# A change to a kernel

A Trainium2 kernel in raw Bass. Each change is traced through the code before it is run; then its result is given, and at the end why.

## The inputs

The reference program's inputs, by name, type and shape:

~~~text
L0_attn_x: float32 [16, 256, 128]
L0_attn_w_attn: float32 [128, 384]
L0_attn_b_attn: float32 [384]
L0_attn_w_proj: float32 [128, 128]
L0_attn_b_proj: float32 [128]
L0_ffn_router_w: float32 [128, 8]
L0_ffn_router_b: float32 [8]
L0_ffn_w1: float32 [8, 128, 1024]
L0_ffn_b1: float32 [8, 1024]
L0_ffn_w2: float32 [8, 512, 128]
L0_ffn_b2: float32 [8, 128]
L1_attn_Wq: float32 [128, 128]
L1_attn_Wk: float32 [128, 128]
L1_attn_Wv: float32 [128, 128]
L1_attn_Wo: float32 [128, 128]
L1_attn_gn_weight: float32 [128]
L1_attn_gn_bias: float32 [128]
L1_ffn_wqkv: float32 [2, 128, 1536]
L1_ffn_q_scale: float32 [2, 64]
L1_ffn_k_scale: float32 [2, 64]
L1_ffn_wo: float32 [2, 512, 128]
L1_ffn_ln_g: float32 [2, 128]
L1_ffn_ln_b: float32 [2, 128]
L1_ffn_w1: float32 [2, 128, 682]
L1_ffn_b1: float32 [2, 682]
L1_ffn_w2: float32 [2, 341, 128]
L1_ffn_b2: float32 [2, 128]
~~~

## The kernel

This version passes the check below. Parts that the changes do not touch are left out, as marked.

~~~python
import numpy as np
from contextlib import ExitStack
from dataclasses import dataclass
from typing import Callable
import concourse.bass as bass
from concourse import mybir
F32 = mybir.dt.float32
BF16 = mybir.dt.bfloat16
ACT = mybir.ActivationFunctionType
ALU = mybir.AluOpType
AX = mybir.AxisListType
P = 128
B, T = 16, 256
# ... lines 14 to 66 left out
def runs(u, total):
    return not isinstance(u, int) or 0 <= u < total
def is_first(u):
    return isinstance(u, int) and u == 0
def at_least(u, n):
    return not isinstance(u, int) or u >= n
def local_attention(nc, g, sem, room, layer, prev, turn=0, load_table=True, tail=None, head=None):
# ... lines 74 to 77 left out
    v_ps, ol = g.bank[2][:, 0:T], (g.bank[2][:, T:2 * T], g.bank[6][:, 0:T])
    s_ps, s_pair, ls = (g.bank[3], g.bank[4]), g.bank_pair3[:, :, 0:T], g.bank_pair3[:, :, T:T + 2]
    sq, t1, t2, t3, ss, lnn, rn, qk, v, hT = (room[x] for x in ("sq", "t1", "t2", "t3", "ss", "lnn", "rn", "qk", "v", "hT"))
    nm, rl, pr, pt, o0, oT = (room[x] for x in ("nm", "rl", "pr", "pt", "o0", "oT"))
    h_zero, proj_ready, sq_ready = sem("h_zero"), sem("proj_ready"), sem("sq_ready")
    h_there = [sem(f"h_there{k}") for k in range(2)]
    rotated, summed, ss_ready, ln_ready, rn_ready = sem("rotated"), sem("summed"), sem("ss_ready"), sem("ln_ready"), sem("rn_ready")
    scaled, turned, qk_ready, s_ready, nm_ready = sem("scaled"), sem("turned"), sem("qk_ready"), sem("s_ready"), sem("nm_ready")
    p_ready, rl_ready, normed, ptp_ready, pt_ready = sem("p_ready"), sem("rl_ready"), sem("normed"), sem("ptp_ready"), sem("pt_ready")
    vp_ready, v_ready, ol_ready, o0_ready, o_ready = sem("vp_ready"), sem("v_ready"), sem("ol_ready"), sem("o0_ready"), sem("o_ready")
    wo_ready, z_ready, masked = sem("wo_ready"), sem("z_ready"), sem("masked")
    mm = nc.tensor.matmul
    def tokens(x, b):
        return x[:, ds(b * T, T)] if not isinstance(b, int) else x[:, b * T:(b + 1) * T]
# ... lines 92 to 105 left out
    def sync(sp):
        for b in range(B):
            z, h = tokens(g.z, b), hT[:, b % 2, :]
# ... lines 109 to 114 left out
    def tensor_body(pe, i, only=None):
        for s, b, k, j in steps(i):
# ... lines 117 to 135 left out
            if runs(u, U):
# ... lines 137 to 139 left out
                for w, q0, spans in ((0, 0, ((0, 0, WIN),)), (1, LD, ((0, 0, P),)), (0, P, ((P, P, WIN), (P + WIN, WIN, WIN))), (1, P + LD, ((P, P, P),))):
                    for col, k0, n in spans:
                        for h in range(2):
                            r = slice(h * LD, (h + 1) * LD)
                            ins = mm(s_ps[h][w * WIN:(w + 1) * WIN, col:col + n], qk[r, j % 2, q0:q0 + WIN], qk[r, j % 2, T + k0:T + k0 + n],
                                     start=False, stop=True, skip_group_check=True)
                ins.then_inc(s_ready, 1)
            u = s - 4
            if runs(u, U):
# ... lines 149 to 155 left out
                for spans in (((0, P, 0), (0, P + WIN, 0)), ((P, P, 1), (P + WIN, WIN, 1))):
                    for r, (q0, n, tile) in enumerate(spans):
                        rows = slice(r * WIN, (r + 1) * WIN)
                        for h in range(2):
                            ins = mm(ol[r][h * LD:(h + 1) * LD, q0:q0 + n], v[rows, j, tile, h * LD:(h + 1) * LD], pt[rows, j % 2, h, q0:q0 + n],
                                     start=(q0 == 0), stop=True, skip_group_check=True)
                ins.then_inc(ol_ready, 1)
# ... lines 163 to 172 left out
            if runs(u, U):
# ... lines 174 to 178 left out
                for h in range(2):
                    for t in range(2):
                        ins = nc.tensor.transpose(pt_ps[:, h * T + t * P:h * T + (t + 1) * P], pr[:, (j - 3) % 2, h, t * P:(t + 1) * P], g.ident32)
# ... lines 182 to 193 left out
            if runs(u, U):
# ... lines 195 to 202 left out
                ins.then_inc(turned, 1)
# ... lines 204 to 206 left out
    def gpsimd(pool):
        def body(i):
            for s, b, k, j in steps(i):
                u = s - 3
                if runs(u, U):
                    pool.wait_ge(rl_ready, S0 + u + 1)
                    x = pr[:, (j - 3) % 2, :, :].rearrange("p h (t n) -> p (h t) n", t=2)
                    pool.tensor_tensor(x, x, rl[:, (j - 3) % 2, :, :].rearrange("p h t -> p (h t)").unsqueeze(2).to_broadcast([P, 4, P]), ALU.mult).then_inc(normed, 1)
                u = s - 1
                if runs(u, U):
# ... lines 217 to 219 left out
                    pool.tensor_tensor(x, x, rn[:, (j - 1) % 2, :].unsqueeze(2).to_broadcast([P, 8, LD]), ALU.mult).then_inc(scaled, 1)
                if runs(s, U):
                    pool.wait_ge(rotated, S0 + s + 1)
                    if at_least(s, 2):
                        pool.wait_ge(turned, S0 + s - 1)
# ... lines 225 to 231 left out
    def scalar_body(act, i, only=None):
        for s, b, k, j in steps(i):
            u = s - 2
            if only is None and runs(u, U):
                act.wait_ge(turned, S0 + u + 1)
                if at_least(u, 2):
                    act.wait_ge(s_ready, S0 + u - 1)
                act.activation(qk[:, j % 2, :], qkT_ps, ACT.Copy).then_inc(qk_ready, 1)
            u = s - 4
            if only is None and runs(u, U):
                act.wait_ge(ptp_ready, S0 + u + 1)
                if at_least(u, 2):
                    act.wait_ge(ol_ready, S0 + u - 1)
                act.activation(pt[:, j % 2, :, :].rearrange("p h n -> p (h n)"), pt_ps, ACT.Copy).then_inc(pt_ready, 1)
# ... lines 246 to 261 left out
            if runs(u, U):
                act.wait_ge(ol_ready, S0 + u + 1)
                if at_least(u, 2):
                    act.wait_ge(o_ready, S0 + u - 1)
                act.activation(o0[:, j % 2, :], ol[0], ACT.Copy).then_inc(o0_ready, 1)
            u = s - 2
            if runs(u, U):
# ... lines 269 to 271 left out
                for h in range(2):
                    for t in range(2):
                        ins = act.activation(pr[:, j % 2, h, t * P:(t + 1) * P], s_ps[h][:, t * P:(t + 1) * P], ACT.Exp,
                                             bias=nm[:, j % 2, h, t:t + 1], accum_out=ls[:, h, t:t + 1])
                ins.then_inc(p_ready, 1)
            if runs(s, U):
                act.wait_ge(vp_ready, S0 + s + 1)
                if at_least(s, 4):
                    act.wait_ge(ol_ready, S0 + s - 3)
                act.activation(v[:, j, :, :].rearrange("p a b -> p (a b)"), v_ps, ACT.Copy).then_inc(v_ready, 1)
# ... lines 282 to 286 left out
    band = g.band_q.unsqueeze(1).to_broadcast([P, 2, BAND])
    def vector_body(dve, i, only=None):
        for s, b, k, j in steps(i):
            u = s - 3
            if only is None and runs(u, U):
                dve.wait_ge(p_ready, S0 + u + 1)
# ... lines 293 to 307 left out
            if only is None and j == 1 and runs(b - 2, B):
                dve.wait_ge(wo_ready, S0 + CH * (b - 1))
                z = tokens(g.z, b - 2)
                dve.tensor_tensor(z, z_ps, z, ALU.add).then_inc(z_ready, 1)
            u = s - 2
            if only is None and runs(u, U):
                dve.wait_ge(s_ready, S0 + u + 1)
                dve.tensor_reduce(nm[:, j % 2, :, :], s_pair.rearrange("p h (t n) -> p h t n", t=2), AX.X, ALU.max, negate=True).then_inc(nm_ready, 1)
            if begins(s, only):
# ... lines 317 to 321 left out
                dve.tensor_tensor(t1[:, j % 2, :], qk_ps, tab[:, 0, :], ALU.mult)
                halves = lambda x: x.rearrange("p (m a e) -> p m a e", m=8, a=2)
                dve.tensor_tensor(halves(t2[:, j % 2, :]), halves(qk_ps)[:, :, ::-1, :], halves(tab[:, 1, :]), ALU.mult).then_inc(rotated, 1)
# ... lines 325 to 327 left out
            if runs(u, U):
# ... lines 329 to 331 left out
                dve.tensor_tensor(oT[:, j % 2, :], ol[1], o0[:, j % 2, :], ALU.add).then_inc(o_ready, 1)
# ... lines 333 to 341 left out
    def free(eng, bank):
        last = (rotated, qk_ready, o_ready, rl_ready, rl_ready, pt_ready, o_ready, z_ready)
        eng.wait_ge(last[bank], B0 + B if bank == 7 else S0 + U)
# ... lines 345 to 349 left out
def constants():
# ... lines 351 to 386 left out
    seen = np.triu(np.ones((P, P)))
    f["tri_01"] = np.concatenate([seen, seen], 1)
# ... lines 389 to 401 left out
def layer_norm(nc, g, sem, room, src, dst, center, mean, shift=False, gain=None, bias=None, load=None, prev=None, load_table=True, turn=0, shifted=0, gained=0, feed=None, banks=((0, 1, 2, 3), (4, 5)), within=None, then=None):
# ... lines 403 to 409 left out
    h_zero, h_low, h_ready, c_ready, sq_ready = sem("h_zero"), sem("h_low"), sem("h_ready"), sem("c_ready"), sem("sq_ready")
    var_ready, ln_ready, r_ready, normed_ready, done = sem("var_ready"), sem("ln_ready"), sem("r_ready"), sem("normed_ready"), sem("done")
# ... lines 412 to 492 left out
    def vector_step(dve, u):
# ... lines 494 to 496 left out
        dve.tensor_tensor(part(dst, u), cb[u % NB], rstd[:, u % NB, :], ALU.mult).then_inc(normed_ready, 1)
        if gain is not None:
            dve.wait_ge(normed_ready, S0 + u + 1)
            dve.tensor_scalar(part(dst, u), part(dst, u), gain, bias, ALU.mult, ALU.add).then_inc(done, 1)
# ... lines 501 to 510 left out
        for (engine, at), ks in within["when"].items():
# ... lines 512 to 516 left out
        if bank in banks[0]:
            eng.wait_ge(normed_ready, S0 + U - NB + banks[0].index(bank) + 1)
        elif bank in banks[1]:
# ... lines 520 to 525 left out
def gated_ffn(nc, g, sem, room, layer, last, prev, turn=0, then=None):
# ... lines 527 to 532 left out
    up_ready, gl_ready, y_ready, down_ready, z_ready, x_ready = (sem(x) for x in ("up_ready", "gl_ready", "y_ready", "down_ready", "z_ready", "x_ready"))
# ... lines 534 to 540 left out
    def tensor(pe):
        def body(i):
            for j in range(2):
                s = 2 * i + j
                if runs(s, U):
                    prev.there(pe, s)
                    for c, (c0, n) in enumerate(HCH):
# ... lines 548 to 554 left out
                        for half in range(2):
                            ins = nc.tensor.matmul(bank(s, c, half)[0:n], w1[:, half * HID + c0:half * HID + c0 + n], part(g.hn, s), start=True, stop=True)
# ... lines 557 to 582 left out
    def vector(dve):
        def body(i):
            for j in range(2):
                s = 2 * i + j
                if runs(s, U):
                    for c, (c0, n) in enumerate(HCH):
# ... lines 589 to 591 left out
                        dve.scalar_tensor_tensor(y[0:n, j, c, :], bank(s, c, 0)[0:n], b1[0:n, c:c + 1], gl[0:n, c, :], ALU.add, ALU.mult).then_inc(y_ready, 1)
# ... lines 593 to 595 left out
                if runs(u, U):
                    dve.wait_ge(down_ready, S0 + u + 1)
                    dve.scalar_tensor_tensor(part(g.z, u), g.bank[down_bank[1 - j]], b2, part(g.z, u), ALU.add, ALU.add).then_inc(z_ready, 1)
                    if last:
                        dve.wait_ge(z_ready, S0 + u + 1)
                        dve.scalar_tensor_tensor(part(g.x, u), part(g.z, u), 0.5, part(g.x, u), ALU.mult, ALU.add).then_inc(x_ready, 1)
        rounds(dve, 2, U // 2 - 1, 2, body)
    def there(eng, s):
        eng.wait_ge(*((x_ready, turn // 2 * U + s + 1) if last else (z_ready, S0 + s + 1)))
    def free(eng, bank):
        if bank in down_bank:
# ... lines 607 to 610 left out
def carve(space, shapes, at=0):
# ... lines 612 to 626 left out
def layers(nc, g, begin, late, l0_tab, r1_tab, x_out, stored):
    W = 2 * T
    with ExitStack() as ctx:
# ... lines 630 to 642 left out
        att = dict(sq=[2, 2 * T], t1=[2, 2 * T], t2=[2, 2 * T], t3=[2, 2 * T], ss=[2, 8], lnn=[2, 8], rn=[2, 8], qk=[2, 2 * T], v=[CH, 2, P],
                   nm=[2, 2, 2], rl=[2, 2, 2], pr=[2, 2, T], pt=[2, 2, T], o0=[2, T], oT=[2, T], hT=[2, T], y=[2, len(HCH), W])
# ... lines 645 to 653 left out
        scratch, at = carve(space, moe)
        g.moe_room = scratch["room"]
        norm_room, at = carve(space, norm)
        ss_room, at = carve(space, small, at)
        assert at <= end
        ss_room.update(carve(space, dict(pr=[4, 2, TRI]))[0])
        behind, at = carve(g.big_rest, {**norm, "gl": [len(HCH), W]})
# ... lines 661 to 666 left out
        def half(prev, n, feed):
# ... lines 668 to 670 left out
            for l in range(2):
                tail = dict(when=IN_TAIL)
                out.append(local_attention(nc, g, of("att"), room, l, out[-1], turn=2 * n + l, load_table=False, tail=tail, head=heads[l]))
                out.append(layer_norm(nc, g, of("norm"), room, g.z, g.hn, g.center, g.mean, shift=True, gain=g.l1_gain[:, l:l + 1], bias=g.l1_bias[:, l:l + 1],
# ... lines 675 to 679 left out
        stages.append(layer_norm(nc, g, of("norm"), norm_room, g.x, g.hn, g.center, g.mean, prev=collected, feed=collected, turn=0))
# ... lines 681 to 686 left out
        stages.append(layer_norm(nc, g, of("norm"), room, g.x, g.hn, g.center, g.mean, prev=stages[-1], turn=4))
        stages.append(retention(nc, g, of("ret"), re_room, g.r1_w.rearrange("p (n c) -> p n c", n=3), r1_tab, stages[-1],
                                lambda pool: attended.there(pool, B // 2 - 1)))
        stages.append(layer_norm(nc, g, of("norm"), room, g.hn, g.hn, g.head_center, g.head_mean, gain=g.r1_gain, bias=g.r1_bias,
# ... lines 691 to 701 left out
def project_residual(nc, g, sem, w, bias, banks, prev, turn):
    W = 2 * T
    S0 = turn * (N // W)
    out_ready, x_ready = sem("out_ready"), sem("x_ready")
    def part(x, s):
        return x[:, s * W:(s + 1) * W]
    def tensor(pe, s):
# ... lines 709 to 713 left out
        nc.tensor.matmul(g.bank[banks[s % 2]], w, part(g.hn, s), start=True, stop=True).then_inc(out_ready, 1)
    def vector(dve, s):
        dve.wait_ge(out_ready, S0 + s + 1)
# ... lines 717 to 723 left out
        if bank in banks:
# ... lines 725 to 731 left out
def small_head_softmax(nc, g, sem, room, w, tab, bias, prev, room_free):
    U = B * EACH
    SLOTS = 4
    head_ps, ol = g.bank[0], g.bank[1][:, 0:T]
    s_ps = ((g.bank[2], g.bank[3]), (g.bank[4], g.bank[5]))
    s_pair = (g.bank_pair2, g.bank_pair4)
    pt_ps = (g.bank[6], g.bank[7])
    hT, xb, turn, qk, qz, vm, nm, ls, rl, pr = (room[x] for x in ("hT", "xb", "turn", "qk", "qz", "vm", "nm", "ls", "rl", "pr"))
    pt = g.z[:, 0:SLOTS * 2 * TRI].rearrange("p (s h n) -> p s h n", s=SLOTS, h=2)
    t1, t2 = (g.z[:, 8 * TRI + n * 2 * T:8 * TRI + (n + 1) * 2 * T] for n in range(2))
    names = ("v_zero", "h_ready", "proj_ready", "xb_ready", "vp_ready", "v_ready", "swapped", "turned", "qk_ready", "qz_ready",
             "s_ready", "nm_ready", "p_ready", "rl_ready", "normed", "pt_ready", "pt_low", "pt_high", "pv_ready", "out_ready")
    (v_zero, h_ready, proj_ready, xb_ready, vp_ready, v_ready, swapped, turned, qk_ready, qz_ready,
     s_ready, nm_ready, p_ready, rl_ready, normed, pt_ready, pt_low, pt_high, pv_ready, out_ready) = (sem(x) for x in names)
    mm = nc.tensor.matmul
    def tokens(x, b):
        return x[:, ds(b * T, T)] if not isinstance(b, int) else x[:, b * T:(b + 1) * T]
# ... lines 749 to 757 left out
    def tensor(pe):
        def project(b):
# ... lines 760 to 766 left out
            for n in range(2):
                ins = mm(head_ps[:, n * T:(n + 1) * T], w[:, n, :], tokens(g.hn, b), start=(n == 0), stop=(n == 1), skip_group_check=True)
# ... lines 769 to 775 left out
        def body(i):
            for s, b, k, e in steps(i):
                if runs(s, U):
                    jj, bank = e // 2, s_ps[e % 2]
                    if e % 2 == 0:
                        pe.wait_ge(qz_ready, 4 * b + jj + 1)
# ... lines 782 to 784 left out
                    if at_least(s, 2):
                        pe.wait_ge(p_ready, s - 1)
                    for n in range(2):
                        mm(bank[n].rearrange("p (a n) -> p a n", a=4)[:, 0:4:2, :], g.ident[:, :], g.tri_q.unsqueeze(1).to_broadcast([P, 2, P]),
                           start=True, stop=False, skip_group_check=True)
                    for t, cols in ((0, slice(0, P)), (1, slice(P, TRI))):
                        for n in range(2):
                            q = 2 * (e % 2) + n
                            r = slice(32 * q, 32 * q + 32)
                            ins = mm(bank[n][:, cols], qz[r, k, jj, t * P:(t + 1) * P], qk[r, k, T:T + (t + 1) * P], start=False, stop=(t == 1), skip_group_check=True)
                    ins.then_inc(s_ready, 1)
# ... lines 796 to 801 left out
                if runs(u, U):
# ... lines 803 to 810 left out
                    for h in range(2):
                        for c in range(3):
                            ins = nc.tensor.transpose(pt_ps[h][:, c * P:(c + 1) * P], pr[:, ee % SLOTS, h, c * P:(c + 1) * P], g.ident32)
                    ins.then_inc(pt_ready, 1)
                u = s - 5
                if e % 2 and runs(u, U):
                    kk, ee = place(k, e, 5)
                    jj = ee // 2
                    pe.wait_ge(pt_low, u + 2)
                    pe.wait_ge(pt_high, u + 2)
                    if ee == 0:
# ... lines 822 to 824 left out
                        if at_least(b, 1):
                            pe.wait_ge(out_ready, b)
                    for q0, col, n, kt in ((0, 0, T, 0), (P, T, P, 1)):
                        for q in range(4):
                            cs = slice(32 * q, 32 * q + 32)
                            ins = mm(ol[cs, q0:q0 + n], vm[:, kk, kt, jj * P + 32 * q:jj * P + 32 * q + 32], pt[:, (ee + q // 2) % SLOTS, q % 2, col:col + n],
                                     start=(jj == 0 and kt == 0), stop=(jj == 3 and kt == 1), skip_group_check=True)
                    ins.then_inc(pv_ready, 1)
# ... lines 833 to 835 left out
    def gpsimd(pool):
        def carry(b):
# ... lines 838 to 843 left out
            pool.tensor_copy(hT[:, :], tokens(g.hn, b)).then_inc(h_ready, 1)
            pool.wait_ge(h_ready, b + 1)
        def total(b, k):
            pool.wait_ge(turned, b + 1)
            if at_least(b, 2):
                pool.wait_ge(s_ready, EACH * (b - 1))
            pool.tensor_tensor(qk[:, k, :], t1[:, :], t2[:, :], ALU.add).then_inc(qk_ready, 1)
            pool.wait_ge(qk_ready, b + 1)
        def body(i):
            for s, b, k, e in steps(i):
                u = s - 1
                if runs(u, U):
                    kk, ee = place(k, e, 1)
                    pool.wait_ge(rl_ready, u + 1)
                    for t, (c0, c1) in enumerate(((0, P), (P, TRI))):
                        x = pr[:, ee % SLOTS, :, c0:c1]
                        ins = pool.tensor_tensor(x, x, rl[:, ee % 2, t, :].unsqueeze(2).to_broadcast([P, 2, c1 - c0]), ALU.mult)
# ... lines 861 to 872 left out
    def scalar(act):
        act.wait_ge(v_zero, 1)
        def biased(b):
            act.wait_ge(proj_ready, b + 1)
            if at_least(b, 1):
                act.wait_ge(turned, b)
# ... lines 879 to 882 left out
        def values(b, k):
            act.wait_ge(vp_ready, b + 1)
            if at_least(b, 2):
                act.wait_ge(pv_ready, 4 * (b - 1))
            for kt in range(2):
                dst = vm[:, k, kt, :].rearrange("p (j x) -> p j x", j=4)[:, :, 0:P].rearrange("p j (g y) -> p j g y", g=4)[:, :, :, 0:SD]
                src = head_ps[:, kt * P:(kt + 1) * P].rearrange("p (g j d) -> p j g d", g=4, j=4)
                ins = act.activation(dst, src, ACT.Copy)
            ins.then_inc(v_ready, 1)
        def body(i):
            for s, b, k, e in steps(i):
                u = s - 1
                if runs(u, U):
# ... lines 896 to 899 left out
                    for t, (c0, c1) in enumerate(((0, P), (P, TRI))):
                        for h in range(2):
                            ins = act.activation(pr[:, ee % SLOTS, h, c0:c1], s_ps[ee % 2][h][:, c0:c1], ACT.Exp,
                                                 bias=nm[:, ee % 2, t, h:h + 1], accum_out=ls[:, ee % 2, t, h:h + 1])
                    ins.then_inc(p_ready, 1)
# ... lines 905 to 909 left out
                if e == 4 and runs(b - 1, B):
                    act.wait_ge(pv_ready, 4 * b)
                    act.activation(tokens(g.hn, b - 1), ol, ACT.Identity, bias=bias[:, 2:3]).then_inc(out_ready, 1)
                u = s - 3
                if runs(u, U):
                    kk, ee = place(k, e, 3)
                    act.wait_ge(pt_ready, u + 1)
                    if at_least(u, 4):
                        act.wait_ge(pv_ready, 4 * of(b, e, 3) + ee // 2 - 1)
                    act.activation(pt[:, ee % SLOTS, 1, :], pt_ps[1][:, 0:TRI], ACT.Copy).then_inc(pt_high, 1)
# ... lines 920 to 922 left out
    def vector(dve):
        def cosines(b):
# ... lines 925 to 927 left out
            dve.tensor_tensor(t1, xb[:, :], tab[:, 0, :], ALU.mult)
        def swap(b):
            dve.stream_shuffle(turn[:, :], xb[:, :], [lane ^ 1 for lane in range(32)]).then_inc(swapped, 1)
        def sines(b):
            dve.wait_ge(swapped, b + 1)
            dve.tensor_tensor(t2, turn[:, :], tab[:, 1, :], ALU.mult).then_inc(turned, 1)
        def queries(b, k, jj):
            dve.wait_ge(qk_ready, b + 1)
            if at_least(b, 2):
                dve.wait_ge(s_ready, EACH * (b - 1))
            dve.tensor_scalar(qz[:, k, jj, :], qk[:, k, 0:T], g.own8[:, jj:jj + 1], None, ALU.mult).then_inc(qz_ready, 1)
        def body(i):
            for s, b, k, e in steps(i):
                if runs(s, U):
                    dve.wait_ge(s_ready, s + 1)
                    if at_least(s, 2):
                        dve.wait_ge(p_ready, s - 1)
                    dve.tensor_reduce(nm[:, e % 2, 0, :], s_pair[e % 2][:, :, 0:P], AX.X, ALU.max, negate=True)
                    dve.tensor_reduce(nm[:, e % 2, 1, :], s_pair[e % 2][:, :, P:TRI], AX.X, ALU.max, negate=True).then_inc(nm_ready, 1)
                u = s - 1
                if runs(u, U):
                    kk, ee = place(k, e, 1)
                    dve.wait_ge(p_ready, u + 1)
                    if at_least(u, 2):
                        dve.wait_ge(normed, u - 1)
                    dve.reciprocal(rl[:, ee % 2, :, :], ls[:, ee % 2, :, :]).then_inc(rl_ready, 1)
                u = s - 3
                if runs(u, U):
                    kk, ee = place(k, e, 3)
                    dve.wait_ge(pt_ready, u + 1)
                    if at_least(u, 4):
                        dve.wait_ge(pv_ready, 4 * of(b, e, 3) + ee // 2 - 1)
                    dve.tensor_copy(pt[:, ee % SLOTS, 0, :], pt_ps[0][:, 0:TRI]).then_inc(pt_low, 1)
                if e == 0 and runs(b, B) and at_least(b, 1):
                    queries(b, k, 3)
                if runs(b + 1, B):
                    if e == 1:
                        cosines(b + 1)
                    if e == 2:
                        swap(b + 1)
                    if e == 3:
                        sines(b + 1)
                    if e >= 5:
                        queries(b + 1, 1 - k, e - 5)
        cosines(0)
        swap(0)
        sines(0)
        for jj in range(4):
            queries(0, 0, jj)
        rounds(dve, 1, B // 2 - 1, 2, body)
    def there(eng, s):
        eng.wait_ge(out_ready, 2 * s + 2)
    def free(eng, bank):
        last = ((turned, B), (out_ready, B), (p_ready, U), (p_ready, U), (p_ready, U), (p_ready, U), (pt_low, U), (pt_high, U))
        eng.wait_ge(*last[bank])
    return Stage(sync=nothing, tensor=tensor, scalar=scalar, vector=vector, gpsimd=gpsimd, there=there, free=free)
def retention(nc, g, sem, room, w, tab, prev, room_free):
# ... lines 985 to 998 stand in the diff
    def steps(i):
        for k in range(2):
            for r in range(ROUNDS):
                yield 2 * (2 * i + k) + r, 2 * i + k, k, r
    def tensor(pe):
        def project(b):
            if at_least(b, 1):
                pe.wait_ge(turned, b)
            if is_first(b):
                prev.there(pe, 0)
                prev.free(pe, 0)
            if isinstance(b, int) and b == 2:
                prev.there(pe, B // 2 - 1)
            for n in range(2):
                ins = mm(head_ps[:, n * T:(n + 1) * T], w[:, n, :], tokens(g.hn, b), start=(n == 0), stop=(n == 1), skip_group_check=True)
            ins.then_inc(proj_ready, 1)
        def values(b):
            pe.wait_ge(h_ready, b + 1)
            if is_first(b):
                prev.free(pe, 1)
            if at_least(b, 1):
                pe.wait_ge(st_ready, b)
            for t in range(2):
                ins = mm(v_ps[:, t * P:(t + 1) * P], hT[:, t * P:(t + 1) * P], w[:, 2, :], start=(t == 0), stop=(t == 1), skip_group_check=True)
            ins.then_inc(vp_ready, 1)
        def keys_by_token(b, k):
            pe.wait_ge(qk_ready, b + 1)
            pe.wait_ge(v_ready, b + 1)
            nc.tensor.transpose(kt_ps, qk[:, k, T:T + P], g.ident32).then_inc(ktp_ready, 1)
        def state(b):
            pe.wait_ge(kt_ready, b + 1)
            mm(st_ps, kt[:, :], vn[:, :], start=True, stop=True).then_inc(stp_ready, 1)
        def body(i):
            for s, b, k, r in steps(i):
                if r == 0 and runs(b, B):
                    keys_by_token(b, k)
                if runs(b, B):
                    pe.wait_ge(kz_ready, 4 * b + 2 * r + 2)
                    if is_first(s):
                        for bank in range(3, 7):
# ... lines 1039 to 1044 stand in the diff
                            for q in range(4):
                                rs = slice(32 * q, 32 * q + 32)
                                ins = mm(s_ps[q][:, cs], kz[rs, k, 2 * r + jl, t * P:(t + 1) * P], qk[rs, k, t * P:(t + 1) * P],
                                         start=(jl == 0 and t == 0), stop=(jl == 1 and t == 1), skip_group_check=True)
                    ins.then_inc(s_ready, 1)
                if r == 1 and runs(b + 1, B):
                    values(b + 1)
# ... lines 1052 to 1057 stand in the diff
                            prev.free(pe, (2, 7)[bb])
                        if at_least(bb, 2):
                            pe.wait_ge(out_ready, bb - 1)
                    for jl in range(2):
                        jj = 2 * rr + jl
                        for t in range(2):
                            for q in range(4):
                                ins = mm(ol[kk][32 * q:32 * q + 32, t * P:(t + 1) * P], vm[:, kk, t, jj * P + 32 * q:jj * P + 32 * q + 32],
                                         pr[:, rr, jl, q, t * P:(t + 1) * P], start=(jj == 0 and t == 0), stop=False, skip_group_check=True)
                        ins.then_inc(pv_ready, 1)
                    if rr == 1:
                        pe.wait_ge(st_ready, bb + 1)
                        mm(ol[kk][:, P:T], st[:, kk, :], qk[:, kk, P:T], start=False, stop=True, skip_group_check=True).then_inc(ol_ready, 1)
                if r == 0 and runs(b, B):
                    state(b)
                if r == 0 and runs(b + 2, B):
                    project(b + 2)
        project(0)
        values(0)
        project(1)
        rounds(pe, 1, B // 2 - 1, 2, body)
    def gpsimd(pool):
        def carry(b):
            if at_least(b, 1):
                pool.wait_ge(vp_ready, b)
            if is_first(b):
                prev.there(pool, 0)
            if isinstance(b, int) and b == 2:
                prev.there(pool, B // 2 - 1)
            pool.tensor_copy(hT[:, :], tokens(g.hn, b)).then_inc(h_ready, 1)
            pool.wait_ge(h_ready, b + 1)
        def rotate(b, k):
            pool.wait_ge(turned, b + 1)
            pool.tensor_tensor(t2[:, :], turn[:, :], tab[:, 1, :], ALU.mult).then_inc(t2_ready, 1)
            pool.wait_ge(t2_ready, b + 1)
            if at_least(b, 2):
# ... lines 1094 to 1105 stand in the diff
        carry(0)
        rotate(0, 0)
        rounds(pool, 1, B // 2 - 1, 1, body)
    def scalar(act):
        def values(b, k):
            act.wait_ge(vp_ready, b + 1)
            if at_least(b, 2):
                act.wait_ge(pv_ready, 4 * (b - 1))
            for t in range(2):
                dst = vm[:, k, t, :].rearrange("p (j x) -> p j x", j=4)[:, :, 0:P].rearrange("p j (g y) -> p j g y", g=4)[:, :, :, 0:SD]
                src = v_ps[:, t * P:(t + 1) * P].rearrange("p (g j d) -> p j g d", g=4, j=4)
                act.activation(dst, src, ACT.Copy)
            act.activation(vn[:, :], v_ps[:, 0:P], ACT.Copy).then_inc(v_ready, 1)
        def keys(b, k, jj):
            act.wait_ge(qk_ready, b + 1)
            if at_least(b, 2):
                act.wait_ge(s_ready, ROUNDS * (b - 1))
            act.activation(kz[:, k, jj, :], qk[:, k, T:2 * T], ACT.Copy, scale=g.own8[:, jj:jj + 1]).then_inc(kz_ready, 1)
        def keys_by_token(b):
            act.wait_ge(ktp_ready, b + 1)
# ... lines 1126 to 1144 stand in the diff
            keys(0, 0, jj)
        rounds(act, 1, B // 2 - 1, 2, body)
    def vector(dve):
        def rotate(b):
            dve.wait_ge(proj_ready, b + 1)
            if at_least(b, 1):
                dve.wait_ge(qk_ready, b)
            dve.tensor_tensor(t1[:, :], head_ps, tab[:, 0, :], ALU.mult)
            dve.stream_shuffle(turn[:, :], head_ps, [lane ^ 4 for lane in range(32)]).then_inc(turned, 1)
        def state(b, k):
            dve.wait_ge(stp_ready, b + 1)
            if at_least(b, 2):
                dve.wait_ge(ol_ready, b - 1)
            dve.scalar_tensor_tensor(st[:, k, :], st_ps, float(SD), g.head_mean, ALU.mult, ALU.mult).then_inc(st_ready, 1)
        def body(i):
            for s, b, k, r in steps(i):
                if runs(b, B):
                    dve.wait_ge(s_ready, s + 1)
# ... lines 1163 to 1169 stand in the diff
                    rotate(b + 2)
        rotate(0)
        rotate(1)
        rounds(dve, 1, B // 2 - 1, 2, body)
# ... lines 1174 to 1180 stand in the diff
TILES = N // P
REGION = N + P
BLOCKS = TILES + EX - 1
def norm_and_route(nc, g, sem, sb, turn, begin=None, feed=None):
    W = 2 * T
    U = N // W
    PER = W // P
    NB = 3
    GROUPS = ((0, 1), (1, 2), (2, 4), (4, 6), (6, 8))
    ends_with = {u1 - 1: n for n, (u0, u1) in enumerate(GROUPS)}
    MOST = PER * max(u1 - u0 for u0, u1 in GROUPS)
    I32 = mybir.dt.int32
    S0, G0, ONE = (turn - 1) * U, (turn - 1) * len(GROUPS), turn - 1
    FED = (3, 6, 8)
    loads, spare_rows, arrived, rest_there = begin if begin is not None else (None, None, None, nothing)
    sq, lnv, rstd = sb("sq", [P, 4, W]), sb("lnv", [P, 2, W]), sb("rstd", [P, 4, W])
    logit, score = sb("logit", [P, MOST, EX]), sb("score", [P, MOST, EX])
    top, top2 = sb("top", [P, MOST]), sb("top2", [P, MOST])
    onehot = sb("onehot", [P, TILES, EX], BF16)
    count = sb("count", [P, MOST, EX])
    taken = sb("taken", [P, len(GROUPS) + 1, EX])
    added = sb("added", [P, EX])
    total = sb("total", [P, MOST, EX])
    pos = sb("pos", [P, MOST])
    full, full_i = sb("full", [P, EX]), sb("full_i", [P, EX], I32)
    ends = [sb(f"ends{k}", [P, EX]) for k in range(2)]
    owner, owned, row = sb("owner", [P, BLOCKS, EX]), sb("owned", [P, BLOCKS]), sb("row", [P, BLOCKS])
    stop = sb("stop", [P, EX], I32)
    xt = g.moe_room[:, 0:TILES * (P + 1)].rearrange("p (t c) -> p t c", c=P + 1)
    names = ("c_ready", "sq_ready", "var_ready", "ln_ready", "r_ready", "normed_ready", "xt_ps", "xt_ready", "logits_ready", "logged",
             "onehot_ready", "taken_ready", "rank_ready", "rank_read", "place_ready", "stop_ps", "stop_ready", "id_ready", "step", "table_ready")
    (c_ready, sq_ready, var_ready, ln_ready, r_ready, normed_ready, xt_ps, xt_ready, logits_ready, logged,
     onehot_ready, taken_ready, rank_ready, rank_read, place_ready, stop_ps, stop_ready, id_ready, step, table_ready) = (sem(x) for x in names)
    cb, vb = g.bank[0:NB], g.bank[NB:NB + 2]
    lg_ps, rank_ps = (g.bank[k][:, 0:MOST * EX].rearrange("p (t e) -> p t e", e=EX) for k in (5, 6))
    xt_bank = g.bank[7]
    def part(x, s):
        return x[:, s * W:(s + 1) * W]
    def sync(sp):
        if begin is not None:
            loads(sp)
        sp.wait_ge(stop_ready, ONE + 1)
        for e in range(EX):
            at = sp.value_load(stop[0:1, e:e + 1], min_val=0, max_val=EX * REGION)
            sp.dma_start(g.sorted_x[ds(at, P), :], g.spare_rows[:, e, :]).then_inc(g.spared, 16)
        sp.wait_ge(g.spared, 16 * (EX * turn + 1))
    def tensor(pe):
        mm = nc.tensor.matmul
        for s in range(U + 5):
# ... lines 1230 to 1250 left out
            if 0 <= u < U:
# ... lines 1252 to 1260 left out
                for k in range(PER):
                    t = PER * u + k
                    ins = nc.tensor.transpose(xt_bank[:, k * P:(k + 1) * P], g.hn[:, t * P:(t + 1) * P], g.ident32)
# ... lines 1264 to 1267 left out
                for k in range(PER):
                    t = PER * u + k
                    at = t - PER * GROUPS[n][0]
                    ins = mm(lg_ps[:, at, :], g.hn[:, t * P:(t + 1) * P], g.router_w, start=True, stop=True, skip_group_check=True)
                ins.then_inc(logits_ready, 1)
            n = ends_with.get(s - 4)
            if n is not None:
# ... lines 1275 to 1280 left out
                mm(rank_ps[:, 0:k, :], g.ones, taken[:, n, :].unsqueeze(1).to_broadcast([P, k, EX]), start=True, stop=False, skip_group_check=True)
# ... lines 1282 to 1288 left out
    def scalar(act):
        if begin is not None:
            act.preload_act_table_set(LN_EXP)
        for s in range(U + 4):
            u = s - 4
            if u >= 0:
                act.wait_ge(xt_ps, S0 + u + 1)
                act.activation(xt[:, PER * u:PER * (u + 1), 0:P], xt_bank.rearrange("p (t c) -> p t c", t=PER), ACT.Copy).then_inc(xt_ready, 1)
# ... lines 1297 to 1312 left out
    def vector(dve):
# ... lines 1314 to 1318 left out
        def choose(n):
# ... lines 1320 to 1322 left out
            each = lambda x: x.unsqueeze(1).to_broadcast([P, k, EX])
            one = lambda x: x.unsqueeze(2).to_broadcast([P, k, EX])
# ... lines 1325 to 1330 left out
            link(dve.tensor_tensor(sc, sc, each(g.down8), ALU.mult))
# ... lines 1332 to 1337 left out
        def place(n):
# ... lines 1339 to 1342 left out
            dve.tensor_tensor(total[:, 0:k, :], rank_ps[:, 0:k, :], onehot[:, t0:t1, :], ALU.mult).then_inc(rank_read, 1)
# ... lines 1344 to 1347 left out
        for s in range(U + 5):
# ... lines 1349 to 1352 left out
            if 0 <= u < U:
                dve.wait_ge(r_ready, S0 + u + 1)
                dve.tensor_tensor(part(g.hn, u), cb[u % NB], rstd[:, u % 4, :], ALU.mult).then_inc(normed_ready, 1)
# ... lines 1356 to 1363 left out
        each = lambda x: x.unsqueeze(1).to_broadcast([P, BLOCKS, EX])
        one = lambda x: x.unsqueeze(2).to_broadcast([P, BLOCKS, EX])
        dve.wait_ge(stop_ps, ONE + 1)
        dve.tensor_copy(stop[:, :], rank_ps[:, 0, :]).then_inc(stop_ready, 1)
        link(dve.scalar_tensor_tensor(full[:, :], g.region, -float(P), rank_ps[:, 0, :], ALU.mult, ALU.add))
# ... lines 1369 to 1383 left out
        link(dve.tensor_scalar(full[:, :], full[:, :], -1.0, float(REGION // P), ALU.mult, ALU.add))
        link(dve.tensor_tensor(owner[:, :, :], owner[:, :, :], each(full[:, :]), ALU.mult))
        link(dve.reduce_sum(row[:, :], owner[:, :, :], AX.X))
        link(dve.tensor_tensor(row[:, :], row[:, :], g.block_of, ALU.add))
        link(dve.tensor_scalar(row[:, :], row[:, :], float(P), None, ALU.mult))
# ... lines 1389 to 1403 left out
def experts(nc, g, sem, turn, prev):
# ... lines 1405 to 1409 left out
    room, at = {}, 0
# ... lines 1411 to 1415 left out
    xb_ready = [sem(f"xb_ready{k}") for k in range(DEEP)]
    stored = g.scattered
    in_turn = [len(range(k, BLOCKS, DEEP)) for k in range(DEEP)]
    names = ("xT_ps", "xT_ready", "up_staged", "down_staged", "g_ready", "a_ready", "sg_ready", "y_ready", "down_ready", "out_ready", "id_ready")
    xT_ps, xT_ready, up_staged, down_staged, g_ready, a_ready, sg_ready, y_ready, down_ready, out_ready, id_ready = (sem(x) for x in names)
# ... lines 1421 to 1437 left out
    def gpsimd(pool):
# ... lines 1439 to 1441 left out
        for s in range(BLOCKS + 4):
# ... lines 1443 to 1449 left out
            if u >= 0:
                pool.wait_ge(id_ready, S0 + u + 1)
                pool.wait_ge(out_ready, S0 + u + 1)
                pool.indirect_dma_start(out=g.token_y, out_offset=bass.IndirectOffsetOnAxis(ap=ids[:, u:u + 1], axis=0),
                                        in_=out[:, u % DEEP, :], in_offset=None).then_inc(stored[u % DEEP], 16)
    def tensor(pe):
# ... lines 1456 to 1461 left out
        for s in range(BLOCKS + 2):
# ... lines 1463 to 1478 left out
            if u >= 0:
                pe.wait_ge(down_staged, S0 + u + 1)
                pe.wait_ge(y_ready, S0 + u + 1)
                if u >= 2:
                    pe.wait_ge(out_ready, S0 + u - 1)
# ... lines 1484 to 1486 left out
    def scalar(act):
        for s in range(BLOCKS + 1):
            if s < BLOCKS:
# ... lines 1490 to 1492 left out
                act.activation(xT[:, s % 2, :], g.bank[0][:, 0:P], ACT.Copy).then_inc(xT_ready, 1)
# ... lines 1494 to 1502 left out
    def vector(dve):
        if turn == 1:
            dve.wait_ge(g.early_there, 16)
        for s in range(BLOCKS + 3):
            u, m = s - 3, (s - 3) % 2
            if u >= 0:
# ... lines 1509 to 1511 left out
                dve.tensor_tensor(out[:, u % DEEP, :], down_ps[m][:, 0:P], w_down[m][:, FH:DOWN], ALU.add).then_inc(out_ready, 1)
            u, m = s - 1, (s - 1) % 2
            if 0 <= u < BLOCKS:
                e = expert_of(dve, u)
                if u >= 2:
                    dve.wait_ge(out_ready, S0 + u - 1)
# ... lines 1518 to 1520 left out
                for c in range(WC):
                    cs = slice(c * P, (c + 1) * P)
                    ins = dve.scalar_tensor_tensor(y[:, m, cs], a_ps[m][:, cs], w_up[m][:, 2 * FH + c:2 * FH + c + 1], sg[:, m, cs], ALU.add, ALU.mult)
# ... lines 1524 to 1531 left out
def collect(nc, g, sem, turn, prev):
# ... lines 1533 to 1536 left out
    turned, x_ready = sem("turned"), sem("x_ready")
# ... lines 1538 to 1542 left out
    def tensor(pe, q):
# ... lines 1544 to 1548 left out
        ins.then_inc(turned, 1)
    def vector(dve, q):
        dve.wait_ge(turned, S0 + q + 1)
        x = g.x[:, q * 4 * P:(q + 1) * 4 * P]
        dve.scalar_tensor_tensor(x, g.bank[banks[q % 2]], 0.5, x, ALU.mult, ALU.add).then_inc(x_ready, 1)
# ... lines 1554 to 1556 left out
        if bank in banks:
# ... lines 1558 to 1565 left out
    out, at = {}, 0
# ... lines 1567 to 1574 left out
def program(nc, x_in, common_in, early_in, late_in, const_in, const16_in, x_out):
    f, b = constants()
    f, b = ({k: v.shape[1] for k, v in c.items()} for c in (f, b))
    with ExitStack() as ctx:
# ... lines 1579 to 1582 left out
        big = sb("big", [P, max(n_early, n_late)])
        c32, c16 = split_columns(cf, f), split_columns(cb, b)
        w = {**split_columns(wt, sizes(COMMON)), **split_columns(big, sizes(EARLY)), **split_columns(big, sizes(LATE))}
        g = Shared()
        g.center = c32["center"]
        g.mean = c32["mean"]
        g.ones = c32["ones"]
        g.tiny = c32["tiny"]
        g.l1_base = c32["l1_base"]
        g.l0_tab = c32["l0_tab"]
        g.r1_tab = c32["r1_tab"]
        g.head_center = c32["head_center"]
        g.head_mean = c32["head_mean"]
        g.before, g.ones16 = c16["before"], c16["ones16"]
        g.region = c32["region"]
        g.ident32 = c32["ident32"]
        g.tri_01 = c32["tri_01"]
        g.down8 = c32["down8"]
        g.own8 = c32["own8"]
        g.row_of = c32["row_of"]
        g.spare = c32["spare"]
        g.block_of = c32["block_of"]
        g.ident = c16["ident"]
        g.tri_q = c16["tri_q"]
        g.band_q = c16["band_q"]
        g.router_w = w["router_w"]
        g.router_b = w["router_b"]
        g.l0_w1 = w["l0_w1"]
        g.l0_w2 = w["l0_w2"]
        g.l0_w = w["l0_w"]
        g.l0_qkv_b = w["l0_qkv_b"]
        g.l0_wp = w["l0_wp"]
        g.l0_bp = w["l0_bp"]
        g.r1_w = w["r1_w"]
        g.r1_wo = w["r1_wo"]
        g.r1_gain = w["r1_gain"]
        g.r1_bias = w["r1_bias"]
        g.l1_w = w["l1_w"]
        g.l1_wo = w["l1_wo"]
        g.l1_s = w["l1_s"]
        g.l1_gain = w["l1_gain"]
        g.l1_bias = w["l1_bias"]
        g.l1_w1 = w["l1_w1"]
        g.l1_b1 = w["l1_b1"]
        g.l1_w2 = w["l1_w2"]
        g.l1_b2 = w["l1_b2"]
# ... lines 1629 to 1635 stand in the diff
        tabs = sb("tabs", [P, 2, 2, 2 * T])
        l0_tab, r1_tab = (x.rearrange("p (a n) -> p a n", a=2) for x in (g.l0_tab, g.r1_tab))
        base = g.l1_base.rearrange("p (a t n d) -> p a t n d", a=2, t=2, n=2)
        g.big_rest = big[:, n_late:]
        g.l1_wqkv = [g.l1_w[:, l * 3 * CH * P:(l + 1) * 3 * CH * P].rearrange("p (n c k) -> p n c k", n=3, c=CH) for l in range(2)]
        g.l1_wo = [g.l1_wo[:, l * CH * P:(l + 1) * CH * P].rearrange("p (c k) -> p c k", c=CH) for l in range(2)]
        g.l1_tab = [tabs[:, l] for l in range(2)]
        g.l1_w1 = [g.l1_w1[:, l * 2 * HID:(l + 1) * 2 * HID] for l in range(2)]
        g.l1_b1 = [g.l1_b1[:, l * 6:(l + 1) * 6] for l in range(2)]
        g.l1_w2 = [g.l1_w2[:, l * 3 * P:(l + 1) * 3 * P].rearrange("p (c k) -> p c k", c=3) for l in range(2)]
        g.l1_b2 = [g.l1_b2[:, l:l + 1] for l in range(2)]
        g.sorted_x = nc.dram_tensor("sorted_x", (EX * REGION + (EX - 1) * P, P + 1), F32, kind="Internal").ap()
        g.token_y = nc.dram_tensor("token_y", (N + (2 * EX - 1) * P, P), F32, kind="Internal").ap()
        g.spared = ctx.enter_context(nc.semaphore("spared"))
        HEAD = sum(f[k] for k in FIRST)
        head_there, loaded, zeroed, named = (ctx.enter_context(nc.semaphore(x)) for x in ("head_there", "loaded", "zeroed", "named"))
        x_there = [ctx.enter_context(nc.semaphore(f"x_there{q}")) for q in range(4)]
        g.early_there, g.tabled = (ctx.enter_context(nc.semaphore(x)) for x in ("early_there", "tabled"))
        def first_loads(sp):
            sp.dma_start(cf[:, 0:HEAD], const_in[:, 0:HEAD]).then_inc(head_there, 16)
            for q in range(4):
                sp.dma_start(g.x[:, q * N // 4:(q + 1) * N // 4], x_in[:, q * N // 4:(q + 1) * N // 4]).then_inc(x_there[q], 16)
            sp.dma_start(wt[:, :], common_in).then_inc(loaded, 16)
            sp.dma_start(cf[:, HEAD:], const_in[:, HEAD:]).then_inc(loaded, 16)
            sp.dma_start(cb[:, :], const16_in).then_inc(loaded, 16)
            sp.dma_start(big[:, 0:n_early], early_in).then_inc(g.early_there, 16)
            sp.wait_ge(named, 1)
            sp.dma_start(g.sorted_x[EX * REGION:, :].rearrange("(k p) c -> p k c", p=P), g.spare_rows[:, EX:, :]).then_inc(g.spared, 16)
        def spare_rows(pool):
            pool.memset(g.spare_rows[:, :, :], 0.0).then_inc(zeroed, 1)
            pool.wait_ge(zeroed, 1)
            pool.wait_ge(loaded, 48)
            pool.tensor_copy(g.spare_rows[:, :, P].bitcast(mybir.dt.uint32), g.spare).then_inc(named, 1)
            pool.wait_ge(named, 1)
        def rest_there(eng):
            eng.wait_ge(loaded, 48)
        def arrived(pe, s):
            if s == 0:
                pe.wait_ge(head_there, 16)
            if s % 2 == 0:
                pe.wait_ge(x_there[s // 2], 16)
        def scaled_tabs(pool):
            pool.wait_ge(g.early_there, 16)
            for l in range(2):
                for a in range(2):
                    for n in range(2):
                        at = ((l * 2 + a) * 2 + n) * LD
                        out = tabs[:, l, a].rearrange("p (t n h d) -> p t n h d", t=2, n=2, h=2)[:, :, n]
                        once = base[:, a, :, n, :].unsqueeze(2).to_broadcast([P, 2, 2, LD])
                        by = g.l1_s[:, at:at + LD].unsqueeze(1).unsqueeze(1).to_broadcast([P, 2, 2, LD])
                        pool.tensor_tensor(out, once, by, ALU.mult).then_inc(g.tabled, 1)
# ... lines 1687 to 1694 left out
def lay_out(x):
# ... lines 1696 to 1738 left out
    for name, keys in (("common", COMMON), ("early", EARLY), ("late", LATE)):
        out[name] = np.ascontiguousarray(np.concatenate([w[k].reshape(P, -1) for k in keys], 1))
# ... lines 1741 to 1754 left out
~~~

## The check

Each version is built for the chip and then run in the instruction-level simulator with its race detector on. The run must end, and the outputs must be finite and agree with the reference within bounds. A version can fail by a data race, a semaphore race, a deadlock, NaN or inf, wrong values, a read of memory that it has not written, or a refusal by the build. The simulator fills memory that was never written with NaN and refuses most reads of bytes that still belong to an earlier tile.

## Change 1, to the kernel above

~~~diff
--- before.py
+++ after.py
@@ -985,14 +985,14 @@
     ROUNDS = 2
     head_ps, side_ps = g.bank[0], g.bank[1]
     v_ps, kt_ps, st_ps = side_ps[:, 0:T], side_ps[:, T:T + P], side_ps[:, T + P:2 * T]
-    s_ps = g.bank[3:7]
+    s_ps, s_ps_last = g.bank[3:7], g.bank[6]
     ol = (g.bank[2], g.bank[7])
     hT, turn, qk, kz, vm, vn, kt, st, t1, t2 = (room[x] for x in ("hT", "turn", "qk", "kz", "vm", "vn", "kt", "st", "t1", "t2"))
     pr = g.z[:, :].rearrange("p (r j q n) -> p r j q n", r=ROUNDS, j=2, q=4)
     names = ("v_zero", "h_ready", "proj_ready", "vp_ready", "v_ready", "turned", "t2_ready", "qk_ready", "kz_ready", "ktp_ready", "kt_ready",
-             "stp_ready", "st_ready", "s_ready", "p_ready", "pv_ready", "ol_ready", "out_ready")
+             "stp_ready", "st_ready", "s_ready", "p_ready", "last_there", "p_last", "pv_ready", "ol_ready", "out_ready")
     (v_zero, h_ready, proj_ready, vp_ready, v_ready, turned, t2_ready, qk_ready, kz_ready, ktp_ready, kt_ready,
-     stp_ready, st_ready, s_ready, p_ready, pv_ready, ol_ready, out_ready) = (sem(x) for x in names)
+     stp_ready, st_ready, s_ready, p_ready, last_there, p_last, pv_ready, ol_ready, out_ready) = (sem(x) for x in names)
     mm = nc.tensor.matmul
     def tokens(x, b):
         return x[:, ds(b * T, T)] if not isinstance(b, int) else x[:, b * T:(b + 1) * T]
@@ -1039,6 +1039,7 @@
                             prev.free(pe, bank)
                     if at_least(s, 1):
                         pe.wait_ge(p_ready, 2 * s)
+                        pe.wait_ge(last_there, s)
                     for jl in range(2):
                         for t in range(2):
                             cs = slice(jl * T + t * P, jl * T + (t + 1) * P)
@@ -1052,6 +1053,7 @@
                 bb, kk, rr = (b, k, 0) if r else (b - 1, 1 - k, 1)
                 if runs(bb, B):
                     pe.wait_ge(p_ready, 2 * s)
+                    pe.wait_ge(p_last, s)
                     if rr == 0:
                         pe.wait_ge(v_ready, bb + 1)
                         if isinstance(bb, int) and bb < 2:
@@ -1094,12 +1096,22 @@
                 pool.wait_ge(ol_ready, b - 1)
             pool.tensor_tensor(qk[:, k, :], t1[:, :], t2[:, :], ALU.add).then_inc(qk_ready, 1)
             pool.wait_ge(qk_ready, b + 1)
+        def last_group(s, r):
+            pool.wait_ge(last_there, s + 1)
+            x = pr[:, r, :, 3, :]
+            pool.tensor_tensor(x, x, g.tri_01.unsqueeze(1).to_broadcast([P, 2, T]), ALU.mult).then_inc(p_last, 1)
+            pool.wait_ge(p_last, s + 1)
         def body(i):
             for k in range(2):
                 b = 2 * i + k
                 if runs(b + 1, B):
                     carry(b + 1)
+                if runs(b, B):
+                    last_group(2 * b, 0)
+                if runs(b + 1, B):
                     rotate(b + 1, 1 - k)
+                if runs(b, B):
+                    last_group(2 * b + 1, 1)
         room_free(pool)
         pool.memset(vm, 0.0).then_inc(v_zero, 1)
         pool.wait_ge(v_zero, 1)
@@ -1126,19 +1138,24 @@
             if at_least(b, 1):
                 act.wait_ge(stp_ready, b)
             act.activation(kt[:, :], kt_ps, ACT.Copy).then_inc(kt_ready, 1)
+        def last_group(s, r):
+            act.wait_ge(s_ready, s + 1)
+            if at_least(s, 2):
+                act.wait_ge(pv_ready, 2 * (s - 1))
+            act.activation(pr[:, r, :, 3, :], s_ps_last.rearrange("p (j n) -> p j n", j=2), ACT.Copy).then_inc(last_there, 1)
         def body(i):
             for s, b, k, r in steps(i):
-                if r == 0:
-                    if runs(b, B):
-                        keys_by_token(b)
-                    if runs(b - 1, B):
-                        act.wait_ge(ol_ready, b)
-                        act.activation(tokens(g.hn, b - 1), ol[1 - k][:, 0:T], ACT.Copy).then_inc(out_ready, 1)
-                    if runs(b + 1, B):
-                        for jj in range(4):
-                            keys(b + 1, 1 - k, jj)
+                if r == 0 and runs(b, B):
+                    keys_by_token(b)
+                if runs(b, B):
+                    last_group(s, r)
+                if r == 0 and runs(b - 1, B):
+                    act.wait_ge(ol_ready, b)
+                    act.activation(tokens(g.hn, b - 1), ol[1 - k][:, 0:T], ACT.Copy).then_inc(out_ready, 1)
                 if r == 1 and runs(b + 1, B):
                     values(b + 1, 1 - k)
+                    for jj in range(4):
+                        keys(b + 1, 1 - k, jj)
         act.wait_ge(v_zero, 1)
         values(0, 0)
         for jj in range(4):
@@ -1163,7 +1180,7 @@
                     if at_least(s, 2):
                         dve.wait_ge(pv_ready, 2 * (s - 1))
                     for jl in range(2):
-                        dve.tensor_tensor(pr[:, r, jl, :, :], g.bank_quad3[:, :, jl * T:(jl + 1) * T], g.tri_01.unsqueeze(1).to_broadcast([P, 4, T]), ALU.mult).then_inc(p_ready, 1)
+                        dve.tensor_tensor(pr[:, r, jl, 0:3, :], g.bank_trio3[:, :, jl * T:(jl + 1) * T], g.tri_01.unsqueeze(1).to_broadcast([P, 3, T]), ALU.mult).then_inc(p_ready, 1)
                 if r == 0 and runs(b, B):
                     state(b, k)
                 if r == 1 and runs(b + 2, B):
@@ -1174,7 +1191,7 @@
     def there(eng, s):
         eng.wait_ge(out_ready, 2 * s + 2)
     def free(eng, bank):
-        last = {0: (turned, B), 1: (st_ready, B), 2: (out_ready, B), 7: (out_ready, B)}
+        last = {0: (turned, B), 1: (st_ready, B), 2: (out_ready, B), 6: (last_there, 2 * B), 7: (out_ready, B)}
         eng.wait_ge(*last.get(bank, (p_ready, 4 * B)))
     return Stage(sync=nothing, tensor=tensor, scalar=scalar, vector=vector, gpsimd=gpsimd, there=there, free=free)
 EX, FH = 8, 512
@@ -1629,7 +1646,7 @@
         psum = ctx.enter_context(nc.psum_tensor("psum", [P, 8, 512], F32))
         g.bank = [psum[:, k, :] for k in range(8)]
         g.bank_pair2, g.bank_pair3, g.bank_pair4 = (psum[:, k:k + 2, :] for k in range(2, 5))
-        g.bank_quad3 = psum[:, 3:7, :]
+        g.bank_trio3 = psum[:, 3:6, :]
         g.x, g.z, g.hn = sb("x", [P, N]), sb("z", [P, N]), sb("hn", [P, N])
         g.place, g.block_expert = sb("place", [P, TILES], mybir.dt.uint32), sb("block_expert", [P, BLOCKS], mybir.dt.int32)
         g.block_row, g.spare_rows = sb("block_row", [P, BLOCKS], mybir.dt.int32), sb("spare_rows", [P, 2 * EX - 1, P + 1])
~~~

### Trace

**1. Hunks in order.**
- Header: `s_ps_last = g.bank[6]`, plus two semaphores, `last_there` and `p_last`.
- PE scores: extra wait `last_there >= s`.
- PE value product: extra wait `p_last >= s`.
- Pool: `last_group` multiplies `pr[:, r, :, 3, :]` in place by `tri_01`. It is placed after `carry(b+1)` for s=2b and after `rotate(b+1)` for s=2b+1.
- ACT: `last_group` copies bank 6 into `pr[:, r, :, 3, :]`. `keys(b+1)` moves from r=0 to r=1, after `values`.
- DVE: the mask product covers `0:3` of q, from `bank_trio3`.
- `free`: bank 6 uses `(last_there, 2 * B)`.
- `program`: `bank_quad3` becomes `bank_trio3 = psum[:, 3:6, :]`.

**2. Shapes and legality.** `g.bank[3:7]` gives banks 3, 4, 5, 6, so `s_ps[3]` is bank 6, the same as `s_ps_last`. Scores write columns `jl*T + t*P`, so `"p (j n) -> p j n", j=2` yields [P,2,256], matching `pr[:, r, :, 3, :]`. The DVE operands are all [P,3,256]. `tri_01` has 2P=256 columns, broadcast to [P,2,256]. GpSimd cannot touch PSUM, and the Pool operands are `pr` (in `g.z`) and a constant, both SBUF. ACT reads PSUM and writes SBUF fp32. Together the writers cover q=0..2 and q=3 for both j, so the product reads no unwritten byte.

**3. Does every score get masked once?** DVE masks q 0..2 as before. ACT copies q 3 raw and Pool waits `last_there >= s+1` before masking. For s=0, r=0: ACT brings `last_there` to 1, Pool brings `p_last` to 1. PE at s=1 (r=1) handles bb=b, rr=0, which is round 0, behind `p_ready >= 2` and `p_last >= 1`. At s=2 it handles round 1 behind `p_ready >= 4` and `p_last >= 2`. The values agree.

**4. Bank 6 reuse.** Could PE overwrite bank 6 while ACT reads it? At s, PE waits `last_there >= s`, so the copy of round s-1 is complete. The DVE reads are covered by `p_ready >= 2s`. In parallel DVE reads banks 3 to 5 and ACT reads bank 6. The Trainium skill's PSUM page makes the same bank and quadrant the collision unit, and these banks are disjoint.

**5. Reuse of `pr`.** ACT at s writes the slot of s-2 after `pv_ready >= 2*(s-1)`. PE adds 2 per round, so the value 2(s-1) means rounds 0..s-2 were read. Those reads followed `p_last >= s-1`, so Pool's in-place write of s-2 is also finished. At s=2 that is `pv_ready >= 2`, round 0; at s=31 it is 60, rounds 0..29. Pool and DVE write separate bytes: q 3 is columns 768..1023 and 1792..2047 of each r half, while DVE writes 0..767 and 1024..1791.

**6. First ACT write into `g.z`.** Is an older DVE read of z still open? ACT waits `s_ready >= 1`, and PE at s=0 called `prev.free` for bank 3. In the preceding norm with default banks, bank 3 asks `normed_ready` for S0 + U-4+3+1 = S0 + U, the whole norm of `g.x`. Every chunk of x was final by then, including the feed-forward updates from z. Column 1792 therefore has no pending earlier reader on the printed path.

**7. Moved `keys`.** It runs at ACT b, r=1 and writes `kz[:, 1-k]` for b+1, waiting `s_ready >= 2b` when b+1 is at least 2. That covers both rounds of b-1, the old user of the slot. PE needs `kz_ready >= 4(b+1)+2` only at s=2b+2. The source `qk[:, 1-k]` is rewritten by `rotate(b+3)` after `ol_ready >= b+2`. PE reaches that point only after its round with `kz_ready >= 4(b+1)+4`, so the reads are done.

**8. Waiting cycle, middle trip b=5.** Does any engine wait on something behind its own position?
- PE s=10: transpose needs `qk_ready` 6 and `v_ready` 6, both from trip 4. Scores need `last_there` 10, ACT's s=9 copy, which sits before its `values(5)`.
- ACT: `keys_by_token(5)`, then the s=10 copy needs `s_ready` 11 and `pv_ready` 18; PE gave 18 at s=9. Then `ol_ready` 5 needs PE's s=10 product, behind `p_last` 10.
- Pool gave `p_last` 10 in its previous b, after `rotate(5)`, needing `last_there` 10. Now `carry(6)` needs `vp_ready` 6, present; `last_group(10)` needs `last_there` 11, issued by ACT before its `ol_ready` wait; `rotate(6)` needs `turned` 7 and `ol_ready` 5.
- DVE: `rotate(6)` ran at b=4, r=1, behind `qk_ready` 6, Pool's `rotate(5)`. `state(5)` needs PE's state at s=10, behind `kt_ready` 6, ACT's first act in this trip.
- PE s=11: scores need `last_there` 11. `values(6)` needs `h_ready` 7 (`carry(6)`, ahead of all new Pool waits) and `st_ready` 6.
- ACT s=11: copy needs `s_ready` 12; `values(6)` needs `vp_ready` 7; `keys(6)` needs `qk_ready` 7, from `rotate(6)`. Pool then takes `last_there` 12.

Each wait points backwards, so there is no cycle.

**9. Prologue and end.** ACT runs `values(0)` and `keys(0, 0, jj)` before the loop. Pool at b=0 does `carry(1)`, masks s=0, then `rotate(1)`, whose `turned >= 2` comes from DVE's upfront `rotate(1)`; that needs `qk_ready` 1 from Pool's upfront `rotate(0, 0)`. The body of `rounds` is left out. Pool's arguments `1, B // 2 - 1, 1` fit trips 0, 1..6, 7, and the others' `2` fits one drain trip 8. Pool's b then reaches 15 and masks s=30 and s=31. PE's last product, at s=32, waits `p_ready` 64 and `p_last` 32; totals are 2·32 and 32. `free` on bank 6 waits `last_there` 32, reached exactly.

**10. Pool neighbours.** Pool instructions are no barrier between its cores. The mask stays in its own partitions, and `p_last >= s+1` is waited for afterwards. `carry` and `rotate` touch hT, t2 and qk, none of them in `pr`.

**11. Names.** The only printed use of `bank_quad3` is replaced; omitted lines cannot be checked. Two more semaphores are small against the 256 on the core, of which some are reserved, though the total cannot be formed.

**12. Weighing.** No fault was found. The riskiest access is ACT's write to `pr[:, r, :, 3, :]`, where an older product and Pool's mask used the bytes; `act.wait_ge(pv_ready, 2 * (s - 1))` closes it through PE's `p_last` wait. The remaining risk lies in unseen lines. The forecast is a pass.

Verdict before the run: it passes the check (chance of passing: 90 in 100).

### Result

The version passed the check. It also gave the right result on a Trainium2 chip.

## Why change 1 passed

A near version failed with a data race:

~~~text
RaceCondition: Serialization hazard (Pool instruction with Q7 core 4 writing SBUF partitions 64-79 then Pool instruction with Q7 core 0 writing SBUF partitions 64-79): the earlier instruction is Pool instruction #1024 and engine Pool is only synchronized with Pool instructions through #1022 when the current instruction issues; two Q7 cores both reading, or both writing, the same 16 SBUF partitions at the same time can corrupt data and hang the Pool engine (seen on trn2 hardware). Make the Pool engine wait for the earlier instruction's completion before it issues the current one.
Earlier instruction:
[cut]
~~~

From that version to this one:

~~~diff
--- before.py
+++ after.py
@@ -1101,4 +1101,5 @@
             x = pr[:, r, :, 3, :]
             pool.tensor_tensor(x, x, g.tri_01.unsqueeze(1).to_broadcast([P, 2, T]), ALU.mult).then_inc(p_last, 1)
+            pool.wait_ge(p_last, s + 1)
         def body(i):
             for k in range(2):
~~~

The easy break is Pool's in-place mask, `pool.tensor_tensor(x, x, ..., ALU.mult).then_inc(p_last, 1)`, and the line that guards it is `pool.wait_ge(p_last, s + 1)`. The two versions differ only in that line. PE waits on `p_last` in both, so PE's data order never depended on it.

Without it Pool can issue its next instruction while the mask still runs. The message reports core 4, then core 0, writing partitions 64-79, with Pool synchronized only through #1022 when #1024 is the earlier instruction. Cores count from the operand's start partition: core 4 on 64-79 fits an operand starting at 0, such as the mask, and core 0 there means one starting at 64. The message does not name the pair. The mask is likely #1024. `carry` and `rotate` in retention use all partitions, so the partner is likely the first Pool instruction of a later stage, which is not printed.

The wait makes Pool finish each mask, the last at `p_last` 32, before it issues anything more. The deciding rule is the message's: two cores may not both write the same 16 partitions unsynchronized. The Trainium skill's GPSIMD page supports the premise that program order does not order the cores. The data path holds too: PE reads group 3 of `pr` only after `pe.wait_ge(p_last, s)`.

The trace in hindsight. The forecast was right. Step 10 decided the real risk: it noted that Pool instructions are no barrier and quoted "`p_last >= s+1` is waited for afterwards". It looked for shared bytes only within retention, and did not ask about a following Pool operand with another start partition; step 12 ranked a different access as riskiest.

Step 6 is incomplete in "Column 1792 therefore": what it says of that column holds, but the first ACT copy writes columns 768..1023 and 1792..2047, so it begins at 768. Its argument covers both.

Step 6 also rested on left-out values of `S0` and `NB`, and step 9 on the unprinted body of `rounds`. The run settles the doubts about a waiting cycle, the final counts and names in unseen lines.

To carry over. To carry over: when a Pool instruction is added as possibly the last of a stage, check that Pool itself has its completion behind a wait (direct, or through another engine's later signal) or an explicit drain before its next instruction that shares its bytes or has another start partition, a later stage's included; another engine's wait on that semaphore alone does not do this.
